# A change to a kernel

A Trainium2 kernel in raw Bass. Each change is traced through the code before it is run; then its result is given, and at the end why.

## The inputs

From the reference program:

~~~python
kernel_name = 'mk_lm_tower_d1_tok_ids1024_r4_c0cdb6'
~~~

The reference program's inputs, by name, type and shape:

~~~text
x: int32 [4, 1024]
L0_tok_coeff_weight: float32 [50257, 4]
L0_tok_base_embed_weight: float32 [4, 256]
L0_tok_lang_bias: float32 [4, 256]
L0_attn_Wv: float32 [256, 256]
L0_attn_bv: float32 [256]
L0_attn_Wo: float32 [256, 256]
L0_attn_bo: float32 [256]
L0_ffn_moe_router: float32 [256, 8]
L0_ffn_moe_w13: float32 [8, 256, 1024]
L0_ffn_moe_w2: float32 [8, 512, 256]
~~~

## The kernel

This version passes the check below. Parts that the changes do not touch are left out, as marked.

~~~python
import math
from contextlib import ExitStack
import concourse.bass as bass
from concourse import mybir
F32 = mybir.dt.float32
BF16 = mybir.dt.bfloat16
F16 = mybir.dt.float16
I32 = mybir.dt.int32
U32 = mybir.dt.uint32
ALU = mybir.AluOpType
ACT = mybir.ActivationFunctionType
X = mybir.AxisListType.X
ds = bass.ds
P = 128
NBATCH, S, D = 4, 1024, 256
# ... lines 16 to 20 left out
NB = 4
NA = NB + 1
E, FF = 8, 512
# ... lines 24 to 28 left out
XROWS = XC0 + NB
# ... lines 30 to 38 left out
DE = D + E
# ... lines 40 to 43 left out
WIDE, BUFS, RING = 3, 2, 4
EARLY = 3
# ... lines 46 to 56 left out
class Carve:
    def __init__(self, room):
        self.room, self.at = room, 0
    def __call__(self, name, shape, dt=F32):
# ... lines 61 to 63 left out
        view = self.room[0:shape[0], self.at:self.at + words]
        self.at += -(-words // 8) * 8
        assert self.at <= self.room.shape[1], (name, self.at, self.room.shape)
# ... lines 67 to 81 left out
def attention(g, ins, out, sem, tmp, early, late, initial):
    PS, w13, w2 = g.PS, ins["w13"], ins["w2"]
    wo_s = g.shared[:, EARLY * 4 * D + RING * WIDE * 512:].rearrange("p (c d) -> p c d", c=2)
    base_s, lb_s, cst_s = early("base_s", [NB, D]), early("lb_s", [NB, D]), early("cst_s", [NB, D])
    bt, bc, msum = g.bt_ext[:, 0:D], early("bc", [NB, D]), early("msum", [NB, 2])
    wvT_s, bc_bc = early("wvT_s", [P, 2, D]), early("bc_bc", [P, 2, NB, NB])
# ... lines 88 to 95 left out
    quad, a_res = late("quad", [P, KT, NB, NB]), late("a_res", [P, 2, KT, NA])
# ... lines 97 to 103 left out
    kr_ready, kq_in, kr_copied, kr_saved = sem("kr_ready"), sem("kq_in"), sem("kr_copied"), sem("kr_saved")
# ... lines 105 to 112 left out
    ures, rc = tmp("ures", [P, 512]), tmp("rc", [P, 2, E])
    first_rows = tmp.room[:, 0:XBUF * XW]
    assert tmp.at >= XBUF * XW
    qf = tmp("qf", [P, 2, S], BF16)
    bo_wide, m_blk = tmp("bo_wide", [P, 2, H]), tmp("m_blk", [P, 2, 2, 2, NJ, NB])
# ... lines 118 to 121 left out
    z, z_blk = tmp("z", [P, 2, 4, NJ // 2, NB]), tmp("z_blk", [P, 2, 2, P])
    h1s, xn, rows = tmp("h1s", [P, 2, 2, DE]), tmp("xn", [P, 2, D]), tmp("rows", [P, 2, 2, XW], I32)
# ... lines 124 to 144 left out
    tmp.at = max(tmp.at, EXPERTS_ROOM)
# ... lines 146 to 148 left out
    u_mm, u_read, u_step, qf_ready = sem("u_mm"), sem("u_read"), sem("u_step"), sem("qf_ready")
# ... lines 150 to 160 left out
    wo_in, blank_in, ex_in = sem("wo_in"), sem("blank_in"), sem("ex_in")
    router_mm, router_copied = sem("router_mm"), sem("router_copied")
# ... lines 163 to 167 left out
    ACC, UB = 6, 7
# ... lines 169 to 196 left out
    def sync(sp):
# ... lines 198 to 211 left out
        def weights_and_keys():
# ... lines 213 to 215 left out
            for n in range(NB):
# ... lines 217 to 219 left out
            sp.dma_start(g.rt_s[:], ins["router"].rearrange("(c p) e -> p c e", p=P)).then_inc(later_in, 16)
            sp.dma_start(g.bo_col[:], ins["bo_col"]).then_inc(later_in, 16)
            sp.dma_start(g.bo_s[:], ins["bo"]).then_inc(later_in, 16)
            sp.dma_start(g.woT_s[:, :, 0:D], ins["woT"].rearrange("(c p) e -> p c e", p=P)).then_inc(later_in, 16)
            sp.dma_start(wo_s, ins["wo"].rearrange("(c p) d -> p c d", p=P)).then_inc(wo_in, 16)
            sp.wait_ge(kr_ready, 2)
# ... lines 226 to 230 left out
            sp.wait_ge(router_copied, 3)
            sp.dma_start(g.resid[XC0:XROWS, :], g.bt_ext[:]).then_inc(ex_in, 16)
# ... lines 233 to 262 left out
    def tensor(pe):
        def query_product(grp, half):
            n, b, hg = 2 * grp + half, grp // HG, grp % HG
            if n >= 1:
                pe.wait_ge(u_read, n)
# ... lines 268 to 297 left out
                last = pe.matmul(PS[32 * slot:32 * slot + 32, ACC, :], g.va[:, KT * (grp // HG) + kt, c, :],
                                 prob[:, (4 * quad + slot) % (RING * WIDE), :],
                                 start=kt == 0 and c == 0, stop=kt == KT - 1 and c == 1)
            last.then_inc(summed, 1)
        def fold(grp):
            pe.wait_ge(acc_copied, grp + 1)
            pe.wait_ge(u_read, min(2 * grp + 4, 2 * GROUPS))
            if grp >= 1:
                pe.wait_ge(rank_read, grp)
            if initial and grp == 0:
                pe.wait_ge(consts_ready, 1)
                pe.wait_ge(pair_copied, KT)
            batch = preparing(grp, 1)
            if batch is not None:
                pe.wait_ge(xT_copied, 2 * batch + 2)
            batch = preparing(grp, 2)
            if batch is not None:
                pe.wait_ge(own_read, batch + 1)
            for i in range(4):
                last = pe.matmul(PS[:, UB, 64 * i:64 * i + 64], acc_s[:, P * i:P * i + P],
                                 g.fold_sel[:], start=True, stop=True)
            last.then_inc(folded, 1)
        def turn(grp):
            pe.wait_ge(fold_read, grp + 1)
            for kk in range(2):
                last = pe.transpose(PS[0:NR, UB, ZT + P * kk:ZT + P * kk + P],
                                    z[:, grp % 2, 2 * kk:2 * kk + 2].rearrange("p h j n -> p (h j n)"), g.ident[:])
            last.then_inc(z_turned, 1)
        def tile_rows(grp, kk):
            t = tile_of(grp, kk)
            if initial and grp == 0:
                pe.wait_ge(ex_in, 16)
                pe.wait_ge(heads_ready, 1)
                pe.wait_ge(router_copied, 5)
            if initial and grp == HG:
                pe.wait_ge(heads_in, 16 * (NBATCH - 1))
            if kk == 0:
                pe.wait_ge(z_placed, grp + 1)
            else:
                pe.wait_ge(h_copied, 2 * grp + 1)
            pe.matmul(PS[:, UB, 0:DE], g.xT[0:XROWS, P * t:P * t + P], g.resid[:], start=True, stop=False)
            pe.matmul(PS[:, UB, 0:DE], z_blk[:, grp % 2, kk, :], g.pair[:, t % KT, :], start=False, stop=True).then_inc(h_mm, 1)
        def last_residuals():
            for kk in range(2):
                t = tile_of(LAST, kk)
                pe.matmul(PS[:, kk, 0:DE], g.xT[0:XROWS, P * t:P * t + P], g.resid[:], start=True, stop=False)
        def last_rows():
            pe.wait_ge(z_placed, LAST + 1)
            for kk in range(2):
                t = tile_of(LAST, kk)
                pe.matmul(PS[:, kk, 0:DE], z_blk[:, LAST % 2, kk, :], g.pair[:, t % KT, :], start=False, stop=True).then_inc(h_mm, 1)
        def slot_table():
            pe.wait_ge(hot_ready, 1)
            for k in range(4):
                pe.matmul(PS[:, 0, 0:ECOLS], row_hot[:, k, :], tile_hot[:, k, :], start=k == 0, stop=False)
            pe.wait_ge(table_copied, 1)
            pe.matmul(PS[:, 0, 0:ECOLS], table_f[:], g.ident[:, 0:ECOLS], start=False, stop=True).then_inc(table_turned, 1)
        def rank(grp):
            pe.wait_ge(chosen_ready, grp + 1)
            pe.wait_ge(u_read, min(2 * grp + 6, 2 * GROUPS))
            batch = preparing(grp + 1, 1)
            if batch is not None:
                pe.wait_ge(xT_copied, 2 * batch + 1)
            batch = preparing(grp + 1, 2)
            if batch is not None:
                pe.wait_ge(xq_copied, batch + 1)
            if initial and grp + 1 == GROUPS - HG:
                pe.wait_ge(flag_set, 1)
            pick = chosen[:].rearrange("p t e -> p (t e)")
            pe.matmul(PS[:, UB, TRI:TRI + 2 * E], g.tri_b[:], pick, start=True, stop=True)
            pe.matmul(PS[:, UB, TOT:TOT + 2 * E], g.ones_b[:], pick, start=True, stop=True).then_inc(rank_mm, 1)
        def pair_product(k):
            pe.wait_ge(blk_ready, k + 1)
            if k >= 1:
                pe.wait_ge(pair_copied, k)
            if k == KT // 2:
                pe.wait_ge(u_read, 4)
            for c in range(2):
                last = pe.matmul(PS[:, UB, 0:DE], m_blk[:, k % 2, c].rearrange("p h j n -> p (h j n)"),
                                 g.woT_s[:, c, :], start=c == 0, stop=c == 1)
# ... lines 378 to 396 stand in the diff
            for c in range(2):
                pe.matmul(PS[0:H, UB, 64:64 + DE], g.m_rep[:, :, NB], g.woT_s[:, c, :], start=c == 0, stop=False)
            pe.matmul(PS[0:H, UB, 64:64 + D], g.ones[0:1, 0:H], g.bo_s[:], start=False, stop=False)
            for c in range(2):
                last = pe.matmul(PS[0:H, UB, 64 + D:64 + DE], bo_wide[:, c, :], rc[:, c, :], start=False, stop=c == 1)
            last.then_inc(router_mm, 1)
        def turn_tokens(batch, half, bank):
            pe.wait_ge(xtok_ready, batch + 1)
            for t in range(4):
                last = pe.transpose(PS[0:QROWS, bank, P * t:P * t + P], xtok[:, 4 * half + t, :], g.ident[:])
            last.then_inc(xT_mm, 1)
        def turn_keys(batch, bank):
            pe.wait_ge(ak_ready, batch + 1)
            for t in range(KT):
                last = pe.transpose(PS[:, bank, :].bitcast(BF16)[:, P * t:P * t + P],
                                    ak_rep[:, t].rearrange("p k r -> p (k r)"), g.identb[:])
            last.then_inc(ak_mm, 1)
        def own_scores(batch, bank):
            pe.wait_ge(xT_copied, 2 * batch + 2)
            for c in range(2):
                last = pe.matmul(PS[PART * c:PART * c + H, bank, :], kq[XR0:QROWS, :],
                                 g.xT[XR0:QROWS, S * batch + 512 * c:S * batch + 512 * c + 512], start=True, stop=True)
            last.then_inc(own_mm, 1)
        def weights_and_keys():
            pe.wait_ge(dve_out, BC)
            for c in range(2):
                last = pe.transpose(PS[:, 0, NB * c:NB * c + NB], bc[:, P * c:P * c + P], g.ident[0:NB, 0:NB])
            last.then_inc(pe_step, 1)
            pe.wait_ge(dve_out, BCT)
            pe.wait_ge(wv_in, 16)
            for c in range(2):
                for k in range(2):
                    last = pe.matmul(PS[:, 1, NB * c:NB * c + NB], wvT_s[:, k, P * c:P * c + P], g.bcT[:, k, :],
                                     start=k == 0, stop=k == 1)
            last.then_inc(pe_step, 1)
            pe.wait_ge(dve_out, PROD)
            for k in range(2):
                last = pe.matmul(PS[:, 3, 0:NB * NB], g.ones[:], bc_bc[:, k].rearrange("p m n -> p (m n)"),
                                 start=k == 0, stop=k == 1)
            last.then_inc(pe_step, 1)
            pe.wait_ge(dve_out, KMOV)
            for k in range(2):
                last = pe.matmul(PS[XR0:XC0, 4, :], m5T[:, k, :], kmov[:, k].rearrange("p h r -> p (h r)"),
                                 start=k == 0, stop=k == 1)
            last.then_inc(pe_step, 1)
            for k in range(2):
                last = pe.matmul(PS[0:PART, 6, :], m5_rows[:, k, :], kmov[:, k].rearrange("p h r -> p (h r)"),
                                 start=k == 0, stop=k == 1)
            last.then_inc(pe_step, 1)
            pe.wait_ge(dve_out, MMASK)
            for k in range(2):
# ... lines 448 to 453 stand in the diff
        def worst_own():
            pe.wait_ge(all_ready, 1)
            pe.transpose(PS[0:1, UB, 0:H], all_own[:], g.ident[0:H, 0:H]).then_inc(all_mm, 1)
        def after(quad):
# ... lines 458 to 468 stand in the diff
                if at in (11, 12, 13, 14):
                    pair_product(at - 7)
            f = first_gap(grp)
            second = f + 4 if grp == LAST else f + 6
            if grp >= 1:
                if at == f:
                    fold(grp - 1)
                if at == f + 1:
                    turn(grp - 1)
                if at in (f + 3, second):
                    tile_rows(grp - 1, int(at == second))
            if at in (f + 7, f + 9) and 1 <= grp < GROUPS - 1:
                query_product(grp + 1, int(at == f + 9))
            if at in (8, 10) and grp == 0:
                query_product(1, int(at == 10))
            ready = max(12, f + 10)
            if at == ready and preparing(grp, 1):
                pe.wait_ge(u_read, 2 * grp + 4)
                turn_tokens(preparing(grp, 1), 0, UB)
            if at == ready and preparing(grp, 2):
                pe.wait_ge(u_read, 2 * grp + 4)
                turn_keys(preparing(grp, 2), UB)
            if at == ready and initial and grp == GROUPS - HG:
                pe.wait_ge(u_read, 2 * grp + 4)
                worst_own()
            if at == (10 if grp == LAST else 14) and grp >= 1:
                rank(grp - 1)
            if at == 15 and preparing(grp, 1):
                pe.wait_ge(rank_read, grp)
                turn_tokens(preparing(grp, 1), 1, UB)
            if at == 15 and preparing(grp, 2):
                pe.wait_ge(rank_read, grp)
                own_scores(preparing(grp, 2), UB)
        def first_gap(grp):
            return next(at for at in (1, 2, 3) if gap_follows(GQUADS * grp + at))
        def gap_follows(quad):
            return quad % 3 == 2
        if initial:
            weights_and_keys()
            pe.wait_ge(xq_set, 1)
            warm(UB, 12)
            turn_tokens(0, 0, 0)
            turn_tokens(0, 1, 1)
            turn_keys(0, 2)
            pe.wait_ge(kq_in, 16 * NA)
            pe.wait_ge(kr_copied, 1)
            own_scores(0, 4)
            warm(UB, 5)
        query_product(0, 0)
        if initial:
            warm(ACC, 4)
# ... lines 520 to 525 stand in the diff
            warm(ACC, 6)
        quad, waiting = 0, None
        for u in range(UNITS):
            if u + BUFS - 1 < UNITS:
                scores(u + BUFS - 1)
            if waiting is not None:
                after(waiting)
                waiting = None
            while 4 * quad + 3 < WIDE * u and 4 * quad + 3 < ITEMS:
                sums(quad)
                if gap_follows(quad) and quad % GQUADS != GQUADS - 1:
                    waiting = quad
                else:
                    after(quad)
                quad += 1
        if waiting is not None:
            after(waiting)
        while quad < ITEMS // 4:
            sums(quad)
            after(quad)
            quad += 1
        last_residuals()
        fold(LAST)
        warm(4, 2)
        turn(LAST)
        warm(4, 4)
        last_rows()
        warm(4, 6)
        rank(LAST)
        pe.wait_ge(pos_ready, GROUPS)
        warm(4, 11)
        slot_table()
        warm(4, 8)
        pe.wait_ge(near_ready, 1)
        pe.matmul(PS[0:1, 5, 0:1], near_p[:], g.ones[:, 0:1], start=True, stop=True).then_inc(near_mm, 1)
        for n in range(18):
            pe.matmul(PS[:, 0, :], g.ones_b[:], g.ak[:, 0:512], start=True, stop=True)
    def gpsimd(pool):
        def low(n):
            pool.wait_ge(w_hi, n + 1)
            pool.tensor_tensor(pieces[n][2], raw(n), pieces[n][1], ALU.subtract).then_inc(w_lo, 1)
        def note(grp):
            pool.wait_ge(pos_ready, grp + 1)
            for k in range(2):
                for kk in range(2):
                    pool.indirect_dma_start(g.slots, bass.IndirectOffsetOnAxis(
                        pos_i[:, grp % 2, 2 * k + kk:2 * k + kk + 1].bitcast(U32), 0),
                        g.pair_no[:, tile_of(grp, kk), k:k + 1], None,
                        bounds_check=TROWS * P - 1, oob_is_err=True).then_inc(noted[grp % 2], 16)
        def gather(batch):
            for t in range(KT * batch, KT * batch + KT):
                pool.indirect_dma_start(g.cw[:, t, :], None, ins["coeff"],
                                        bass.IndirectOffsetOnAxis(g.xi[:, t:t + 1].bitcast(U32), 0)).then_inc(gathered[batch], 16)
        def values(batch):
            pool.wait_ge(xtok_ready, batch + 1)
            for c in range(2):
                last = pool.tensor_copy(g.va[:, KT * batch:KT * batch + KT, c, 8 * c:8 * c + NA], xa)
            last.then_inc(va_ready, 1)
        def constants():
            step = Chain(pool, pool_step)
            own_head = g.xT[0:H, 0:S]
            step(pool.memset(g.xT[0:XR0, 0:S], 0.0))
            step(pool.memset(own_head, 1.0))
            step(pool.affine_select(own_head, own_head, [[1, S]], ALU.is_ge, 0.0, 0, -NR))
            pool.affine_select(own_head, own_head, [[-1, S]], ALU.is_ge, 0.0, NR - 1, NR).then_inc(heads_ready, 1)
            step(pool.memset(g.fold_sel[:], 0.0))
            picks = g.fold_sel[:].rearrange("p (c s r) -> p c s r", c=2, s=4)
            step(pool.affine_select(picks, picks, [[-8, 2], [-32, 4], [-1, 8]], ALU.not_equal, 1.0, 0, 1))
            step(pool.affine_select(tri_f[:], g.ones[:], [[1, P]], ALU.is_gt, 0.0, 0, -1))
            step(pool.tensor_copy(g.tri_b[:], tri_f[:]))
            step(pool.memset(g.ones_b[:], 1.0))
            step(pool.iota(g.iota_i[:], [[1, P]], 0, 0))
            step(pool.tensor_copy(g.iota_r[:], g.iota_i[:]))
            step(pool.iota(g.iota_i[:, 0:E], [[S * NBATCH, E]], 0, 0))
            step(pool.tensor_copy(g.expert_base[:], g.iota_i[:, 0:E]))
            step(pool.iota(g.iota_i[:, 0:ECOLS], [[0, ECOLS // 2], [2 * P, 2]], 2 * T, 2))
            step(pool.tensor_copy(g.spare_row[:], g.iota_i[:, 0:ECOLS]))
            step(pool.iota(g.pair_no[:], [[2 * P, NT], [1, 2]], 0, 2))
            step(pool.memset(g.blank[:], 4 * T))
            pool.sem_inc(consts_ready, 1)
# ... lines 606 to 649 left out
    def scalar(act):
# ... lines 651 to 675 left out
        for u in range(UNITS):
# ... lines 677 to 679 left out
            n, buf, at = len(unit_items(u)), WIDE * (u % BUFS), WIDE * (u % RING)
            act.activation(prob[:, at:at + n, :].rearrange("p n q -> p (n q)"),
# ... lines 682 to 701 left out
    def vector(dve):
        link = Chain(dve, dve_step)
        def query_features(grp, half):
# ... lines 705 to 708 left out
            dve.scalar_tensor_tensor(ures[:], u1[:], g.part_c[:, 0:1], PS[:, UB, :], ALU.mult, ALU.add).then_inc(u_read, 1)
            dve.wait_ge(u_read, n + 1)
# ... lines 711 to 717 left out
        def fold_out(grp):
            dve.wait_ge(folded, grp + 1)
            sums = PS[:, UB, 0:256].rearrange("p (i s r) -> p i s r", i=4, s=8)
            dve.reciprocal(rden[:], sums[:, :, :, NB]).then_inc(rden_step, 1)
            dve.wait_ge(rden_step, grp + 1)
            for c in range(2):
                sums = PS[:, UB, 0:256].rearrange("p (i c s r) -> p c s i r", i=4, c=2, s=4)
                last = dve.tensor_tensor(z[:, grp % 2, :, 4 * c:4 * c + 4, :], sums[:, c, :, :, 0:NB],
                                         rden[:].rearrange("p i (c s) -> p c s i", c=2)[:, c].unsqueeze(3).to_broadcast([P, 4, 4, NB]),
# ... lines 727 to 736 left out
        def copy_rows(grp, kk):
# ... lines 738 to 740 left out
            dve.tensor_copy(h1s[:, grp % 2, kk, :], PS[:, kk if grp == LAST else UB, 0:DE]).then_inc(h_copied, 1)
        def choose(grp):
            logit = h1s[:, grp % 2, :, D:DE]
# ... lines 744 to 751 left out
            link(dve.tensor_tensor(picked[:], g.iota_e.unsqueeze(1).to_broadcast([P, 4, E]),
                                   top_f[:].rearrange("p k t -> p (k t)").unsqueeze(2).to_broadcast([P, 4, E]), ALU.is_equal))
# ... lines 754 to 789 left out
        def last_slots():
# ... lines 791 to 793 left out
            link(dve.tensor_tensor(firsts, picked[:], first[3][:].unsqueeze(1).to_broadcast([P, 4, E]), ALU.mult))
# ... lines 795 to 818 left out
        def places_out(grp):
            dve.wait_ge(rank_read, grp + 1)
            link(dve.tensor_tensor(prod[:], picked[:].rearrange("p (k t) e -> p k (t e)", k=2),
                                   place[:].rearrange("p t e -> p (t e)").unsqueeze(1).to_broadcast([P, 2, 2 * E]), ALU.mult))
# ... lines 823 to 851 left out
        def experts_of_tiles():
            link(dve.tensor_tensor(te_f[:], g.iota_r[0:1, 0:ECOLS].unsqueeze(1).to_broadcast([1, E - 1, ECOLS]),
                                   first[3][0:1, 1:E].unsqueeze(2).to_broadcast([1, E - 1, ECOLS]), ALU.is_ge))
# ... lines 855 to 868 left out
        def near_out():
            link(dve.tensor_tensor(apart[:], apart[:], first[3][:].unsqueeze(1).to_broadcast([P, NT, E]), ALU.mult))
# ... lines 871 to 875 left out
        def tokens_shifted(batch):
# ... lines 877 to 879 left out
            dve.tensor_tensor(cw, cw, tmax[:].unsqueeze(2).to_broadcast([P, KT, NB]), ALU.subtract).then_inc(submax, 1)
        def tokens_varied(batch):
            cw = g.cw[:, KT * batch:KT * batch + KT]
            dve.wait_ge(exped, batch + 1)
            link(dve.reduce_sum(csum[:], cw, X))
            link(dve.reciprocal(csum[:], csum[:]))
            link(dve.tensor_tensor(z_c, cw, csum[:].unsqueeze(2).to_broadcast([P, KT, NB]), ALU.mult))
            link(dve.tensor_tensor(quad[:], z_c.unsqueeze(3).to_broadcast([P, KT, NB, NB]),
                                   z_c.unsqueeze(2).to_broadcast([P, KT, NB, NB]), ALU.mult))
            qv = quad[:].rearrange("p t m n -> p t (m n)")
            link(dve.tensor_tensor(qv, qv, g.vb[:].unsqueeze(1).to_broadcast([P, KT, NB * NB]), ALU.mult))
            link(dve.reduce_sum(tvar[:], qv, X))
            link(dve.tensor_scalar(tvar[:], tvar[:], 0.0, EPS, ALU.max, ALU.add))
        def tokens_normal(batch):
            link(dve.tensor_scalar(tseed[:], tvar[:].bitcast(I32), 1, None, ALU.logical_shift_right))
            link(dve.tensor_scalar(trstd[:].bitcast(I32), tseed[:], -1.0, 1597463007.0, ALU.mult, ALU.add))
            for scale in (1.0, 0.25, 0.0625):
                link(dve.scalar_tensor_tensor(tt[:], trstd[:], scale, trstd[:], ALU.mult, ALU.mult))
                link(dve.tensor_tensor(tt[:], tt[:], tvar[:], ALU.mult))
                link(dve.scalar_tensor_tensor(trstd[:], tt[:], -3.0, trstd[:], ALU.add, ALU.mult))
            if batch >= 1:
                dve.wait_ge(va_ready, batch)
            else:
                dve.memset(xa[:, :, NB:NA], 1.0)
            link(dve.scalar_tensor_tensor(xa[:, :, 0:NB], z_c, -0.125, trstd[:].unsqueeze(2).to_broadcast([P, KT, NB]), ALU.mult, ALU.mult))
            dve.tensor_tensor(xtok[:, :, XROWS:QROWS].rearrange("p t (n m) -> p t n m", n=NA),
                              xa.unsqueeze(3).to_broadcast([P, KT, NA, NA]),
                              xa.unsqueeze(2).to_broadcast([P, KT, NA, NA]), ALU.mult).then_inc(xtok_ready, 1)
        def tokens_split(batch):
            slots = ak_one[:, :, 0:NSPLIT * NA].rearrange("p t (s n) -> p t s n", n=NA)
            def twice(src):
                return src.unsqueeze(2).to_broadcast([P, KT, 2, NA])
            dve.tensor_copy(slots[:, :, 5], xa)
            link(dve.tensor_copy(slots[:, :, 0:4:3], twice(xa)))
            link(dve.tensor_tensor(a_res[:, 0], xa, slots[:, :, 0], ALU.subtract))
            link(dve.tensor_copy(slots[:, :, 1:5:3], twice(a_res[:, 0])))
            link(dve.tensor_tensor(a_res[:, 1], a_res[:, 0], slots[:, :, 1], ALU.subtract))
            link(dve.tensor_copy(slots[:, :, 2], a_res[:, 1]))
            dve.tensor_copy(ak_rep[:], ak_one[:].unsqueeze(2).to_broadcast([P, KT, 4, PART])).then_inc(ak_ready, 1)
        def tokens_out(batch, half):
            dve.wait_ge(xT_mm, 2 * batch + half + 1)
            dve.tensor_copy(g.xT[XR0:QROWS, S * batch + 512 * half:S * batch + 512 * half + 512],
                            PS[XR0:QROWS, UB, :]).then_inc(xT_copied, 1)
        def keys_out(batch):
            dve.wait_ge(ak_mm, batch + 1)
            dve.tensor_copy(g.ak[:, S * batch:S * batch + S], PS[:, UB, :].bitcast(BF16)).then_inc(ak_copied, 1)
            dve.tensor_copy(g.xq[0:32, S * batch:S * batch + S].rearrange("p (j r) -> p j r", j=NJ),
                            PS[0:32, UB, :].bitcast(BF16).rearrange("p (r j) -> p j r", j=NJ)).then_inc(xq_copied, 1)
        def own_top(batch, bank):
            dve.wait_ge(own_mm, batch + 1)
            for c in range(2):
                last = dve.tensor_reduce(own[:, c, batch:batch + 1], PS[PART * c:PART * c + H, bank, :].unsqueeze(1), X, ALU.max)
            last.then_inc(own_read, 1)
        def shift_rows(batch):
            dve.wait_ge(own_read, batch + 1)
            link(dve.tensor_tensor(own[:, 2, batch:batch + 1], own[:, 0, batch:batch + 1], own[:, 1, batch:batch + 1], ALU.max))
            link(dve.tensor_scalar(shift_p[:, batch:batch + 1], own[:, 2, batch:batch + 1], -1.0, None, ALU.mult))
            dve.tensor_scalar(g.krb[PART:PART + H, batch % 2, :], g.pat[:], shift_p[:, batch:batch + 1], None, ALU.mult).then_inc(krb_ready, 1)
        def worst_ready():
            dve.tensor_reduce(all_own[:], own[:, 2, :].unsqueeze(1), X, ALU.max).then_inc(all_ready, 1)
        def flag_out():
            dve.wait_ge(all_mm, 1)
            link(dve.tensor_reduce(worst[:, 0:1], PS[0:1, UB, 0:H], X, ALU.max))
            link(dve.tensor_scalar(worst[:, 1:2], worst[:, 0:1], SAFE, None, ALU.is_le))
            dve.tensor_scalar(g.flag[:], worst[:, 1:2], -1.0, 1.0, ALU.mult, ALU.add).then_inc(flag_set, 1)
        def weights_and_keys():
            def give(instruction):
                instruction.then_inc(dve_out, 1)
            dve.memset(g.krb[:], 0.0)
            dve.memset(g.ones[:], 1.0)
            dve.memset(xtok[:, :, 0:XR0], 0.0)
            dve.wait_ge(const_ready, 1)
            link(dve.tensor_scalar(g.ident[:], mod_i[:], float(P), None, ALU.is_equal))
            link(dve.tensor_copy(g.identb[:], g.ident[:]))
            dve.wait_ge(const_ready, 2)
            link(dve.tensor_scalar(head_i[:], head_i[:], 4, None, ALU.logical_shift_right))
            link(dve.tensor_scalar(head_mask[:], head_i[:], 0.0, None, ALU.is_equal))
            dve.memset(g.va[:], 0.0).then_inc(va_zeroed, 1)
            dve.wait_ge(small_in, 16 * 7)
            link(dve.tensor_tensor(base_s[:], base_s[:], lb_s[:], ALU.add))
            link(dve.tensor_scalar(cst_s[:], cst_s[:], 0.1, None, ALU.mult))
            link(dve.scalar_tensor_tensor(bt, base_s[:], float(D) ** 0.5, cst_s[:], ALU.mult, ALU.add))
            link(dve.reduce_sum(msum[:, 0:1], bt, X))
            link(dve.tensor_scalar(msum[:, 1:2], msum[:, 0:1], -1.0 / D, None, ALU.mult))
            give(dve.tensor_scalar(bc[:], bt, msum[:, 1:2], None, ALU.add))
            dve.memset(kq[XR0:QROWS, :], 0.0).then_inc(kr_ready, 1)
            dve.memset(rep[:], 0.0)
            dve.memset(m5_rows[:], 0.0)
            dve.wait_ge(pe_step, 1)
            give(dve.tensor_copy(g.bcT[:], PS[:, 0, 0:2 * NB].rearrange("p (c n) -> p c n", c=2)))
            dve.wait_ge(dve_out, BCT)
            give(dve.tensor_tensor(bc_bc[:], g.bcT[:].unsqueeze(3).to_broadcast([P, 2, NB, NB]),
                                   g.bcT[:].unsqueeze(2).to_broadcast([P, 2, NB, NB]), ALU.mult))
            dve.memset(g.xq[:].bitcast(U32), ONE_PAIR).then_inc(xq_set, 1)
            dve.wait_ge(pe_step, 2)
            dve.tensor_copy(m5T[:, :, NB:NA], bv_s[:].unsqueeze(2))
            give(dve.tensor_copy(m5T[:, :, 0:NB], PS[:, 1, 0:2 * NB].rearrange("p (c n) -> p c n", c=2)))
            dve.wait_ge(dve_out, M5T)
            link(dve.tensor_scalar(rep[:, :, 0:NSPLIT * NA].rearrange("p c (s n) -> p c s n", n=NA),
                                   m5T[:].unsqueeze(2).to_broadcast([P, 2, NSPLIT, NA]), 1.0 / DK ** 0.5, None, ALU.mult))
            dve.tensor_copy(m5_rows[:, :, 0:NSPLIT * NA].rearrange("p c (s n) -> p c s n", n=NA),
                            m5T[:].unsqueeze(2).to_broadcast([P, 2, NSPLIT, NA]))
            for c in range(2):
                last = dve.tensor_tensor(kmov[:, c], rep[:, c].unsqueeze(1).to_broadcast([P, H, PART]),
                                         head_mask[:, c].unsqueeze(2).to_broadcast([P, H, PART]), ALU.mult)
            give(last)
            for c in range(2):
                dve.tensor_tensor(mmask[:, c], m5T[:, c].unsqueeze(1).to_broadcast([P, H, NA]),
                                  head_mask[:, c].unsqueeze(2).to_broadcast([P, H, NA]), ALU.mult)
            link(dve.tensor_scalar(mod_i[:], mod_i[:], DK - 1, None, ALU.bitwise_and))
            give(dve.tensor_scalar(mod_sel[:], mod_i[:], 0.0, None, ALU.is_equal))
            dve.wait_ge(pe_step, 3)
            link(dve.tensor_scalar(g.vb[:], PS[:, 3, 0:NB * NB], 1.0 / D, None, ALU.mult))
            dve.memset(ak_one[:, :, NSPLIT * NA:PART], 0.0)
            dve.wait_ge(const_ready, 3)
            dve.tensor_copy(g.row_no[:], g.iota_p[:])
            link(dve.tensor_scalar(g.iota_p[:], g.iota_p[:], PART - 1, None, ALU.bitwise_and))
            link(dve.tensor_copy(g.part_r[:], g.iota_p[:]))
            for col, lowest in ((0, 3 * NA), (1, 5 * NA)):
                dve.tensor_scalar(g.part_c[:, col:col + 1], g.part_r[:], float(lowest), -1.0, ALU.is_ge, ALU.mult)
            dve.memset(g.pat[:], 0.0).then_inc(dve_step, 1)
            link.n += 1
            dve.wait_ge(dve_step, link.n)
            ones_at = g.pat[:].rearrange("p (h r) -> p h r", h=H)[:, :, 0:NSPLIT * NA]
            ones_at = ones_at.rearrange("p h (s n) -> p h s n", n=NA)[:, :, :, NB]
            dve.tensor_copy(ones_at, g.ident[0:H, 0:H].unsqueeze(2).to_broadcast([H, H, NSPLIT]))
            for c in range(2):
                dve.tensor_copy(g.j_mask[:, c].rearrange("p (q j) -> p q j", q=2),
                                head_mask[:, c].rearrange("p (j q) -> p q j", q=2))
            dve.wait_ge(pe_step, 4)
            dve.tensor_copy(kn[XR0:XC0], PS[XR0:XC0, 4, :].rearrange("p (h r) -> p r h", h=H)[:, 0:NA]).then_inc(kr_ready, 1)
# ... lines 1011 to 1016 stand in the diff
            k_rows = PS[0:PART, 6, :]
            link(dve.tensor_copy(k1[:], k_rows))
            link(dve.scalar_tensor_tensor(kres[:], k1[:], g.part_c[0:PART, 0:1], k_rows, ALU.mult, ALU.add))
            link(dve.tensor_copy(k2[:], kres[:]))
            dve.scalar_tensor_tensor(g.krb[0:PART, 0, :], k2[:], g.part_c[0:PART, 1:2], kres[:], ALU.mult, ALU.add)
            own_top(0, 4)
# ... lines 1023 to 1028 stand in the diff
                                         g.j_mask[:, c].unsqueeze(1).unsqueeze(3).to_broadcast([P, 2, NJ, NB]), ALU.mult)
            last.then_inc(blk_ready, 1)
# ... lines 1031 to 1051 stand in the diff
        def pairs_last():
            for k in range(KT // 2, KT):
                pair_out(k)
                if k + 2 < KT:
                    pair_blocks(k + 2)
        if initial:
            weights_and_keys()
        query_features(0, 0)
        query_features(0, 1)
        if initial:
            dve.scalar_tensor_tensor(g.krb[0:PART, 1, :], k2[:], g.part_c[0:PART, 1:2], kres[:], ALU.mult, ALU.add)
            dve.memset(g.resid[:], 0.0)
            pairs_first()
        for grp in range(GROUPS):
            if preparing(grp - 1, 1):
                tokens_out(preparing(grp - 1, 1), 1)
            if preparing(grp - 1, 2):
                own_top(preparing(grp - 1, 2), UB)
            if grp == (1 if initial else 0):
                if initial:
                    dve.wait_ge(consts_ready, 1)
                link(dve.tensor_copy(run[:, 0, 0, :], g.expert_base[:]))
            if grp >= 2:
                normalise(grp - 2)
            if grp >= 1:
                fold_out(grp - 1)
            if grp >= 2:
                normal_rows(grp - 2)
            if grp == 1:
                dve.wait_ge(blk_zeroed, 1)
            if grp >= 1:
                place_blocks(grp - 1)
            if grp >= 2:
                places_out(grp - 2)
            if grp >= 1:
                copy_rows(grp - 1, 0)
            if grp == LAST:
                rows_cleared()
            if preparing(grp, 0):
                tokens_shifted(preparing(grp, 0))
            if preparing(grp, 1):
                tokens_normal(preparing(grp, 1))
            if preparing(grp, 2):
                tokens_split(preparing(grp, 2))
            if preparing(grp, 3):
                shift_rows(preparing(grp, 3))
            if initial and grp == GROUPS - HG:
                worst_ready()
            if grp >= 1:
                copy_rows(grp - 1, 1)
            if grp + 1 < GROUPS:
                query_features(grp + 1, 0)
            crowded = preparing(grp, 1) or preparing(grp, 2)
            if grp >= 1 and not crowded:
                choose(grp - 1)
            if grp + 1 < GROUPS:
                query_features(grp + 1, 1)
            if grp >= 1 and crowded:
                choose(grp - 1)
            if initial and grp == 0:
                pairs_last()
            if grp >= 2:
                weigh(grp - 2)
            if grp == LAST:
                normalise(grp - 1)
                normal_rows(grp - 1)
                rank_read_out(grp - 1)
                places_out(grp - 1)
            if preparing(grp, 0):
                tokens_varied(preparing(grp, 0))
            if preparing(grp, 1):
                tokens_out(preparing(grp, 1), 0)
            if preparing(grp, 2):
                keys_out(preparing(grp, 2))
            if initial and grp == GROUPS - HG:
                flag_out()
            if 1 <= grp < LAST:
                rank_read_out(grp - 1)
            dve.wait_ge(summed, GQUADS * (grp + 1))
            dve.tensor_scalar(acc_s[:], PS[:, ACC, :], TINY, None, ALU.add).then_inc(acc_copied, 1)
        fold_out(LAST)
        place_blocks(LAST)
        copy_rows(LAST, 0)
        copy_rows(LAST, 1)
        choose(LAST)
        weigh(LAST - 1)
        rank_read_out(LAST)
        tiles_out()
        normalise(LAST)
        places_out(LAST)
        last_rows()
        weigh(LAST)
        last_slots()
        dve.wait_ge(table_in, 16)
        dve.tensor_copy(table_f[:], table_s[:]).then_inc(table_copied, 1)
# ... lines 1147 to 1151 left out
def row_maxima(g, sem, tmp):
    PS = g.PS
# ... lines 1154 to 1168 left out
    def vector(dve):
# ... lines 1170 to 1174 left out
        with dve.Fori(0, NBATCH) as b:
            with dve.Fori(0, KT) as q:
# ... lines 1177 to 1185 left out
                for h in range(H):
                    dve.wait_ge(scored, t * H + h + 1 + FREE)
                    m = 2 + 2 * (h % 2)
                    dve.tensor_reduce(rmax[:, ds(t, 1), h], PS[:, m:m + 2, :].rearrange("p b k -> p (b k)").unsqueeze(1), X, ALU.max).then_inc(maxed, 1)
# ... lines 1190 to 1234 left out
def experts(g, out, sem, tmp, lows_left):
    PS = g.PS
# ... lines 1237 to 1248 left out
    assert tmp.at <= EXPERTS_ROOM
# ... lines 1250 to 1421 left out
def tower(nc, ins, out):
    with ExitStack() as whole:
# ... lines 1424 to 1431 left out
        g.PS = whole.enter_context(nc.psum_tensor("PS", [P, 8, 512], F32))
# ... lines 1433 to 1440 left out
        g.ones = held("ones", [P, P])
# ... lines 1442 to 1452 left out
        g.pair, g.resid = held("pair", [P, KT, DE]), held("resid", [XROWS, DE])
        g.xT = held("xT", [QROWS, T])
        g.woT_s, g.bt_ext, g.bcT = held("woT_s", [P, 2, DE]), held("bt_ext", [NB, DE]), held("bcT", [P, 2, NB])
        g.rt_s, g.bo_col, g.bo_s = held("rt_s", [P, 2, E]), held("bo_col_s", [P, 2]), held("bo_s", [1, D])
# ... lines 1457 to 1460 left out
        g.xi, g.cw, g.vb = held("xi", [P, NT], I32), held("cw", [P, NT, NB]), held("vb", [P, NB * NB])
# ... lines 1462 to 1541 left out
~~~

## The check

Each version is built for the chip and then run in the instruction-level simulator with its race detector on. The run must end, and the outputs must be finite and agree with the reference within bounds. A version can fail by a data race, a semaphore race, a deadlock, NaN or inf, wrong values, a read of memory that it has not written, or a refusal by the build. The simulator fills memory that was never written with NaN and refuses most reads of bytes that still belong to an earlier tile.

## Change 1, to the kernel above

~~~diff
--- before.py
+++ after.py
@@ -378,19 +378,19 @@
             last.then_inc(pair_mm, 1)
         def router_mean():
             pe.wait_ge(later_in, 64)
-            pe.wait_ge(u_read, 2)
+            pe.wait_ge(kr_ready, 2)
             for c in range(2):
-                last = pe.matmul(PS[:, UB, 0:E], g.ones[:], g.rt_s[:, c, :], start=c == 0, stop=c == 1)
+                last = pe.matmul(PS[:, 3, 16:16 + E], g.ones[:], g.rt_s[:, c, :], start=c == 0, stop=c == 1)
             last.then_inc(router_mm, 1)
         def router_products():
             pe.wait_ge(wo_in, 16)
             pe.wait_ge(router_copied, 1)
             for c in range(2):
                 for k in range(2):
-                    pe.matmul(PS[:, UB, 16 + E * c:16 + E * c + E], wo_s[:, k, P * c:P * c + P], rc[:, k, :],
+                    pe.matmul(PS[:, 3, 64 + E * c:64 + E * c + E], wo_s[:, k, P * c:P * c + P], rc[:, k, :],
                               start=k == 0, stop=k == 1)
             for k in range(2):
-                last = pe.matmul(PS[0:NB, UB, 48:48 + E], g.bcT[:, k, :], rc[:, k, :], start=k == 0, stop=k == 1)
+                last = pe.matmul(PS[0:NB, 3, 96:96 + E], g.bcT[:, k, :], rc[:, k, :], start=k == 0, stop=k == 1)
             last.then_inc(router_mm, 1)
         def bias_rows():
             pe.wait_ge(router_copied, 4)
@@ -448,6 +448,8 @@
                 last = pe.matmul(PS[:, 5, 0:H * NA], mod_sel[:], mmask[:, k].rearrange("p h n -> p (h n)"),
                                  start=k == 0, stop=k == 1)
             last.then_inc(pe_step, 1)
+            router_mean()
+            router_products()
         def warm(bank, count):
             for _ in range(count):
                 pe.matmul(PS[:, bank, :], g.xq[XR0:P, 0:P], g.xq[XR0:P, 0:512], start=True, stop=True)
@@ -458,11 +460,9 @@
             grp, at = quad // GQUADS, quad % GQUADS
             if initial and grp == 0:
                 if at == 0:
-                    router_mean()
-                if at == 1:
-                    router_products()
+                    pe.wait_ge(u_read, 2)
+                    bias_rows()
                 if at == 3:
-                    bias_rows()
                     pe.wait_ge(router_copied, 5)
                 if at in (4, 5, 6, 7):
                     pair_product(at - 4)
@@ -520,6 +520,7 @@
         query_product(0, 1)
         if initial:
             warm(ACC, 2)
+            pe.wait_ge(router_copied, 3)
         for u in range(BUFS - 1):
             scores(u)
         if initial:
@@ -1011,6 +1012,7 @@
             tokens_shifted(0)
             dve.tensor_copy(kr[XR0:XC0, :], PS[XR0:XC0, 4, :]).then_inc(kr_copied, 1)
             tokens_varied(0)
+            router_mean_out()
             tokens_normal(0)
             tokens_split(0)
             dve.wait_ge(pe_step, 5)
@@ -1023,6 +1025,7 @@
             shift_rows(0)
             dve.wait_ge(pe_step, 6)
             dve.tensor_copy(g.m_rep[:].rearrange("p h n -> p (h n)"), PS[:, 5, 0:H * NA])
+            router_products_out()
         def pair_blocks(k):
             for c in range(2):
                 last = dve.tensor_tensor(m_blk[:, k % 2, c], g.m_rep[:, 2 * k:2 * k + 2, 0:NB].unsqueeze(2).to_broadcast([P, 2, NJ, NB]),
@@ -1031,21 +1034,23 @@
         def pair_out(k):
             dve.wait_ge(pair_mm, k + 1)
             dve.tensor_copy(g.pair[:, k, :], PS[:, UB, 0:DE]).then_inc(pair_copied, 1)
-        def router_out():
+        def router_mean_out():
             dve.wait_ge(later_in, 64)
             dve.wait_ge(router_mm, 1)
-            dve.scalar_tensor_tensor(rc[:], PS[:, UB, 0:E].unsqueeze(1).to_broadcast([P, 2, E]), -1.0 / D, g.rt_s[:],
+            dve.scalar_tensor_tensor(rc[:], PS[:, 3, 16:16 + E].unsqueeze(1).to_broadcast([P, 2, E]), -1.0 / D, g.rt_s[:],
                                      ALU.mult, ALU.add).then_inc(router_copied, 1)
+        def router_products_out():
             dve.wait_ge(router_mm, 2)
-            dve.tensor_copy(g.bt_ext[:, D:DE], PS[0:NB, UB, 48:48 + E]).then_inc(router_copied, 1)
-            dve.tensor_copy(g.woT_s[:, :, D:DE], PS[:, UB, 16:16 + 2 * E].rearrange("p (c e) -> p c e", c=2)).then_inc(router_copied, 1)
+            dve.tensor_copy(g.bt_ext[:, D:DE], PS[0:NB, 3, 96:96 + E]).then_inc(router_copied, 1)
+            dve.tensor_copy(g.woT_s[:, :, D:DE], PS[:, 3, 64:64 + 2 * E].rearrange("p (c e) -> p c e", c=2)).then_inc(router_copied, 1)
             dve.tensor_copy(bo_wide[:], g.bo_col[:].unsqueeze(2).to_broadcast([P, 2, H])).then_inc(router_copied, 1)
+        def bias_rows_out():
             dve.wait_ge(router_mm, 3)
             dve.tensor_copy(g.resid[0:H, :], PS[0:H, UB, 64:64 + DE]).then_inc(router_copied, 1)
         def pairs_first():
             pair_blocks(0)
             pair_blocks(1)
-            router_out()
+            bias_rows_out()
             for k in range(KT // 2):
                 pair_out(k)
                 pair_blocks(k + 2)
~~~

### Trace

1. The hunks, in order.
- PE `router_mean`: the wait `u_read` 2 becomes `kr_ready` 2, and the output moves from bank UB (7) to bank 3, columns 16:24.
- PE `router_products`: outputs move to bank 3, columns 64:80 and 96:104.
- PE `weights_and_keys`: calls both at its end.
- PE `after(0)`: waits `u_read` 2 and runs `bias_rows` at `at == 0`; `at == 3` keeps only the `router_copied` 5 wait.
- PE before the first `scores`: a new wait for `router_copied` 3.
- DVE `weights_and_keys`: `router_mean_out` follows `tokens_varied(0)`, and `router_products_out` follows the `g.m_rep` copy.
- DVE `router_out` splits into three. `pairs_first` keeps only `bias_rows_out`, with `router_mm` 3 and `router_copied` 5.

2. Bank 3 before the mean. Can PE overwrite columns that DVE still needs, or collide with a read? The prior user is the `bc_bc` product, columns 0:16, read by `link(dve.tensor_scalar(g.vb[:], PS[:, 3, 0:NB * NB], ...))`. That link is waited on, and `kr_ready` reaches 2 only at the later `kn` copy (the first increment is at the `kq` memset). So the read of bank 3 is complete when PE starts. `start=True` clears bits over the bank, as the Trainium skill's PSUM page says, but leaves data, and no group is open there. The ordering holds.

3. Bank 3 between mean and products. Mean raises `router_mm` to 1. DVE waits for it, reads 16:24 into `rc`, and raises `router_copied` to 1. PE waits for that 1 before it writes 64:80 and 96:104, so reader and writer do not meet. Each product group finishes its two k steps before the next starts, so a cleared bit costs no partial sum. Outputs are fp32 and all offsets stay under 512. DVE reads columns 96:104 and 64:80 after `router_mm` 2, matching the writes.

4. Bank 3 and the scores. Score units of three banks, two buffers, plausibly fill banks 0 to 5, so unit 1 would write bank 3. The new `pe.wait_ge(router_copied, 3)` stands before the first `scores`. The increments in DVE order are rc = 1, bt_ext = 2, woT_s = 3, bo_wide = 4, resid = 5. Value 3 covers both reads of bank 3, and they follow the bank 5 read for `m_rep` on the same queue. Closed.

5. Is there a cycle? PE at the end of `weights_and_keys` needs `later_in` 64 (four DMAs of 16: router, bo_col, bo, woT) and `wo_in` 16. SP issues all five before `sp.wait_ge(kr_ready, 2)`. PE also needs `kr_ready` 2, which needs `pe_step` 4, already given. `router_copied` 1 needs DVE past `tokens_varied(0)`, which waits `exped`. PE formerly waited on the same chain through `xtok_ready` in `turn_tokens(0, 0, 0)`, so this adds no edge back to PE. DVE's `own_top(0, 4)` waits `own_mm`, which PE reaches after `turn_keys`, needing `ak_ready` from `tokens_split`, earlier on DVE. The wait for `router_copied` 3 needs DVE past `shift_rows` and `pe_step` 6, given. `query_product(0, 1)` waits `u_read` 1, and DVE gives it after `weights_and_keys`. No cycle is found.

6. `bias_rows` at `at == 0`. It waits `router_copied` 4, so `rc`, `bo_wide`, `woT_s` D:DE and `m_rep` are written; `m_rep` comes earlier on DVE than the increments. UB was last read by `query_features(0, 1)`, and `u_read` 2 precedes. `bias_rows_out` reads UB after `router_mm` 3, and `pair_product(0)` comes after the `router_copied` 5 wait. `query_product(1, 0)` stands at 8. Closed.

7. Operand storage. `wo_s` lies past `EARLY * 4 * D + RING * WIDE * 512` in `g.shared`; which room `late` carves is left out, so overlap with `quad` or `a_res` cannot be judged here.

8. Who else waits on `router_copied`? The counts are the same, but the increments now fire earlier. SP has:
`sp.wait_ge(router_copied, 3)`
`sp.dma_start(g.resid[XC0:XROWS, :], g.bt_ext[:]).then_inc(ex_in, 16)`.
The source is sound: `bt_ext` D:DE is written at count 2. What about the destination? DVE main order is `weights_and_keys()`, `query_features(0, 0)`, `query_features(0, 1)`, the `krb` update, `dve.memset(g.resid[:], 0.0)`, `pairs_first()`. In the earlier version `router_out` was inside `pairs_first`, so counts 1 to 3 came after the memset, and the wait for 3 ordered the DMA behind it. Now count 3 arises inside `weights_and_keys`, before both `query_features` and the memset.

9. Does anything else hold the DMA back? No printed line stands between the wait and the `dma_start`. Earlier SP waits cannot need the memset's successors: SP reaches this point after the `kr` saving work, and the semaphores printed for it (`kr_ready`, `kr_copied`) precede the memset. Lines 226 to 230 are left out, but nothing printed in them ties SP to the memset, and the memset itself carries no increment. Nor does DVE wait on `ex_in` before the memset. The memset covers `[XROWS, DE]`, including the four rows XC0:XROWS that the DMA writes. The two writes have no edge in either direction.

10. Effect by example. After count 3, DVE must still copy `bo_wide` and go through two query features that wait on PE, then memset. The DMA's fixed cost is about 2 us, so it may land before or during the memset. If it lands first, the memset wipes the `bt` rows, and `tile_rows(0, 0)`, which waits `ex_in` 16 and `router_copied` 5, multiplies zeros in place of the `bt` terms. Wrong rows would then follow, but the unordered overlap exists on every schedule and comes first.

11. The other writer of `resid`, `bias_rows_out` on rows 0:H, follows the memset in DVE's program order. It does not protect rows XC0:XROWS.

12. Forecast: the PSUM moves look sound, and no deadlock or semaphore race shows. The fault met first is the SP DMA into `g.resid` rows XC0:XROWS against DVE's `memset(g.resid[:])`, a write-write race opened by moving `router_copied` 3 ahead of the memset. Wrong values rank second, behind the race detector's report.

Verdict before the run: it fails with a data race (chance of passing: 4 in 100).

### Result

The version failed with a data race.

~~~text
RaceCondition: Single-core race (core 0)
WRITE(resid) without proper synchronization with prior op WRITE(resid) that updates ex_in to 16, but this WRITE only waited on ex_in >= 0. The prior op is SDMA packets on HWDGE queue of SP (qSPDynamicHW) engines 0,1,2,3 (#20 on engine 0).
Prior Instruction I-75 :  SP DMACopy wait:S[router_copied]>=3 out=[dt.float32@resid_set+18216:[[264, 4], [1, 264]]] in=[dt.float32@bt_ext_set:[[264, 4], [1, 264]]] queue=qSPDynamicHW mode=Copy oob_is_err=True cce_op=AluOpType.bypass single_packet=False ant_dge_precooked=False  update:S[ex_in]+=16
Current Instruction I-4829 : DVE Memset out=[dt.float32@resid_set:[[264, 73], [1, 264]]] mode=Const constant=0 
~~~

## Trying a fix

Steps 8 and 9 found it: prior I-75 is SP's `router_copied` >= 3 DMA into `g.resid` from byte 18216, and current I-4829 is the 73-row memset, which waited only for `ex_in` >= 0. The memset must precede count 3 on DVE, so it belongs in `weights_and_keys`.

~~~diff
--- before.py
+++ after.py
@@ -950,4 +950,5 @@
             dve.memset(g.ones[:], 1.0)
             dve.memset(xtok[:, :, 0:XR0], 0.0)
+            dve.memset(g.resid[:], 0.0)
             dve.wait_ge(const_ready, 1)
             link(dve.tensor_scalar(g.ident[:], mod_i[:], float(P), None, ALU.is_equal))
@@ -1066,5 +1067,4 @@
         if initial:
             dve.scalar_tensor_tensor(g.krb[0:PART, 1, :], k2[:], g.part_c[0:PART, 1:2], kres[:], ALU.mult, ALU.add)
-            dve.memset(g.resid[:], 0.0)
             pairs_first()
         for grp in range(GROUPS):
~~~

The memset now precedes every `router_copied` increment on DVE, and several waited links follow it, so SP's wait for 3 orders the DMA behind it. `bias_rows_out` still writes rows 0:H afterwards. No count or allocation changes. The remaining risk is a second fault from the earlier router work: the early write of `rc`, whose room `first_rows` shares, or a left-out wait around bank 3. The likely use of `first_rows` is late, so passing is favoured. Chance of passing: 85 in 100.

The patched version passed the check.

The pass confirms that the moved memset removes the reported race; the patched version was not run on a chip. This cures the fault with no added wait and gives up no part of the change. By the printed order, just before `router_mean_out()` would also do (not run). "from byte 18216" is wrong: rows step by 264 elements, so 18216 counts elements. That `rc` shares `first_rows`' room is a guess: `XBUF*XW` is left out.

## Why change 1 failed

Two writes of the same bytes from a DMA queue and DVE need a semaphore edge. Before the change, `router_out` followed the memset on DVE, so count 3 supplied it; the Trainium skill's PSUM page calls that queue strict FIFO.

A chip could be harmed too: DVE and the DMA run independently, so the memset can land last and zero the `bt` rows that `tile_rows` multiplies (not run).

The trace in hindsight. The forecast was right, and by the true cause. Step 8 decided it, and steps 9 and 10 hold as well.

Step 6 is false where it says "`m_rep` comes earlier on DVE than the increments": count 1 comes from `router_mean_out`, before the `g.m_rep` copy; only counts 2 to 5 follow it. The wait for 4 still covers it.

Step 4's bank layout was a guess, step 7 was left open, and step 9 leaned on left-out SP lines; the message settles the last. The check of the patched version reports no fault in the bank 3 moves or the storage of `wo_s`. The wrong values of step 10 were not observed in any run shown.

To carry over. When a semaphore increment is moved earlier in a queue, list every waiter on that count and every read or write that the increment used to follow and no longer does, such as a whole-buffer memset ahead of a DMA into part of it.
